# A change to a kernel

A Trainium2 kernel in raw Bass. Each change is traced through the code before it is run; then its result is given, and at the end why.

## The inputs

From the reference program:

~~~python
kernel_name = 'mk_flamingo_gated_d4_seqx_r8_9b8439'
~~~

The reference program's inputs, by name, type and shape:

~~~text
x: float32 [4, 256, 128]
ctx_1024: float32 [4, 256, 128]
g_xattn: float32 [4]
g_ffn: float32 [4]
L0_xattn_Wq: float32 [128, 128]
L0_xattn_bq: float32 [128]
L0_xattn_Wk: float32 [128, 128]
L0_xattn_bk: float32 [128]
L0_xattn_Wv: float32 [128, 128]
L0_xattn_bv: float32 [128]
L0_xattn_Er: float32 [256, 8]
L0_ffn_gate_w: float32 [2, 128]
L0_ffn_w1: float32 [2, 128, 512]
L0_ffn_b1: float32 [2, 512]
L0_ffn_w2: float32 [2, 512, 128]
L0_ffn_b2: float32 [2, 128]
L0_ffn_sw1: float32 [128, 512]
L0_ffn_sb1: float32 [512]
L0_ffn_sw2: float32 [512, 128]
L0_ffn_sb2: float32 [128]
L1_ffn_gate_w: float32 [6, 128]
L1_ffn_gate_b: float32 [6]
L1_ffn_ew1: float32 [6, 128, 128]
L1_ffn_ew2: float32 [6, 128, 128]
L1_ffn_ew3: float32 [6, 128, 128]
L1_ffn_fc1: float32 [128, 128]
L1_ffn_fc2: float32 [128, 128]
L1_ffn_fc3: float32 [128, 128]
L2_xattn_igate_kernel: float32 [384, 4]
L2_xattn_igate_bias: float32 [4]
L2_xattn_fgate_kernel: float32 [384, 4]
L2_xattn_fgate_bias: float32 [4]
L2_xattn_rms_scale: float32 [32]
L2_ffn_wg: float32 [8, 128]
L2_ffn_w1: float32 [8, 256, 128]
L2_ffn_w3: float32 [8, 256, 128]
L2_ffn_w2: float32 [8, 128, 256]
L3_xattn_W_Q: float32 [16, 128, 8]
L3_xattn_W_K: float32 [16, 128, 8]
L3_xattn_W_V: float32 [16, 128, 8]
L3_xattn_g_w: float32 [128, 128]
L3_xattn_g_b: float32 [128]
L3_xattn_out_w: float32 [128, 128]
L3_xattn_out_b: float32 [128]
L3_ffn_router_w: float32 [4, 128, 4]
L3_ffn_router_b: float32 [4, 4]
L3_ffn_ln_g: float32 [4, 4, 128]
L3_ffn_ln_b: float32 [4, 4, 128]
L3_ffn_w1: float32 [4, 4, 128, 512]
L3_ffn_b1: float32 [4, 4, 512]
L3_ffn_w2: float32 [4, 4, 512, 128]
L3_ffn_b2: float32 [4, 4, 128]
~~~

## The kernel

This version passes the check below. Parts that the changes do not touch are left out, as marked.

~~~python
from contextlib import ExitStack
import numpy as np
import concourse.bass as bass
from concourse import mybir
F32 = mybir.dt.float32
BF16 = mybir.dt.bfloat16
ALU = mybir.AluOpType
ACT = mybir.ActivationFunctionType
AX = mybir.AxisListType.X
P = 128
D = 128
S = 256
T = 4
HALF = T * P
NB = HALF // S
H = 16
HD = D // H
MH = 4
MD = D // MH
NEG = -1e30
F0 = 512 // P
E1, E2, E3, L3 = 6, 8, 4, 4
# ... lines 23 to 25 left out
RUNS_A = ((0, 1), (0, 1), (0, 2), (1, 2))
RUNS_B = ((0, 3), (0, 2), (0, 1))
NSTACK = HD * len(PARTS_A)
SEGMENTS = [("att0", 0), ("att0", 1), ("ffn0", 0), ("ffn0", 1), ("att1", 0), ("ffn1", 0), ("att1", 1),
            ("ffn1", 1), ("att2", 0), ("att2", 1), ("ffn2", 0), ("ffn2", 1), ("att3", 0), ("att3", 1)]
# ... lines 31 to 41 stand in the diff
        ("att3", 1): [("body1", "att3", 1), ("body2", "att3", 1), ("head", "moe0", 0)],
        ("moe0", 0): [("body1", "moe0", 0), ("tail", "att3", 1), ("body2", "moe0", 0), ("head", "moe0", 1)],
    }
    out = [("head",) + segments[0]]
    for k, seg in enumerate(segments):
        before = segments[k - 1] if k else None
        after = segments[k + 1] if k + 1 < len(segments) else None
        if seg in special:
            out += [s for s in special[seg] if s[1:] in segments]
            continue
        early = before and before[0][:3] == "moe"
        if early:
            out += [("tail",) + before]
        out += [("body1",) + seg]
        if before and before[0] != "att1" and not early:
            out += [("tail",) + before]
        if after:
            out += [("head",) + after]
        out += [("body2",) + seg]
    if segments[-1][0] != "moe3" and segments[-1][0] != "att1":
        out += [("tail",) + segments[-1]]
    return out
ROWS = {"sel": (0, MH), "b2": (32, E3), "er": (64, HD)}
def _columns(parts):
    at, n = {}, 0
    for name, w in parts:
        at[name] = (n, w)
# ... lines 69 to 89 left out
        self.n[sem.name] = self.n.get(sem.name, 0) + by
        return self.n[sem.name]
    def last(self, sem):
        return self.n[sem.name]
class Turn:
# ... lines 95 to 101 stand in the diff
    def use(ring, *label, half=None):
        bank = rings[ring][count[ring] % len(rings[ring])]
# ... lines 104 to 109 stand in the diff
            use("a", "xt"), use("d", "q"), use("d", "k"), use("d", "v")
        if kind == ("att0", "body1"):
            for c in range(16):
                use("d", "rel", c)
                if c % 2:
                    use("a", "rel", c // 2)
        if kind == ("att0", "body2"):
# ... lines 117 to 124 left out
        if kind == ("ffn0", "body1"):
            use("o", "out")
            for c in range(F0):
                use("a", "h", FFN0_ORDER[0], c)
            use("a", "masked", 0), use("a", "masked", 1)
            for c in range(F0):
                use("a", "h", FFN0_ORDER[1], c)
        if kind == ("ffn0", "body2"):
# ... lines 133 to 139 stand in the diff
            for e in body_experts(name, part):
                for c in range(CHUNKS[name]):
                    use("a", "gate", e, c), use("d", "up", e, c)
                use("o", "y", e)
        if kind == ("att2", "head"):
            use("a", "xt"), use("d", "gates")
        if kind == ("att2", "body1"):
            use("d", "cols")
# ... lines 148 to 159 left out
        if name == "att3" and part[:4] == "body":
            b = int(part == "body2")
            for p in range(H // 2):
                if (part, hf, p) == PROJECT_0:
                    use("a", "yt", half=0), use("d", "proj", half=0)
                if p % 4 == 0:
                    use("s", "outT", b, p // 4)
                    use("o", "out", b, p // 4)
                if p % 2 == 0:
                    use("a", "off", b, p // 2)
# ... lines 170 to 175 stand in the diff
        if kind == ("moe", "head"):
            use("a", "xt"), use("a", "xh"), use("d", "logits")
        if kind == ("moe", "body1"):
            use("d", "combT"), use("d", "bias")
        if name[:3] == "moe":
            for e in body_experts(name, part):
                for c in range(F0):
                    use("a", "h", e, c)
                use("o", "y", e)
    return turns
# ... lines 186 to 192 stand in the diff
PROJECT_0 = ("body2", 1, 2)
FFN0_ORDER = (2, 0, 1)
# ... lines 195 to 203 stand in the diff
        def sem(name):
            return stack.enter_context(nc.semaphore(name))
        X = sb("X", [P, 2, T, D])
        XN = sb("XN", [P, 2, T, D])
        XT = sb("XT", [P, 2, HALF])
        CT = sb("CT", [P, 2, HALF])
        CX = sb("CX", [P, 2, T, D])
# ... lines 211 to 217 left out
        W = sb("W", [P, max(NW0 + NW1, NW2)])
        arena = sb("arena", [P, 3 * 32 * P])
        hidden = sb("hidden", [P, 2, F0, HALF])
        q6_all = sb("q6", [64 + NSTACK, H, HALF], BF16)
        k6_all = sb("k6", [64 + NSTACK, H, HALF], BF16)
        er6_all = sb("er6", [64 + NSTACK, 384], BF16)
        q6, k6, er6 = ([t_[64 * hf:64 * hf + NSTACK] for hf in range(2)] for t_ in (q6_all, k6_all, er6_all))
# ... lines 225 to 237 left out
        sums = sb("sums", [P, 64])
# ... lines 239 to 250 left out
        def scr(at, *shape):
            return cut(scratch, at, *shape)
# ... lines 253 to 263 left out
        ident = sm("ident")
        addmask = sm("addmask")
        w0, w1, w2 = W[:, 0:NW0], W[:, NW0:NW0 + NW1], W[:, 0:NW2]
        relD = arena[:, 0:2 * 32 * P].rearrange("p (c i) -> p c i", i=P)
        relO = arena[:, 2 * 32 * P:3 * 32 * P].rearrange("p (c i) -> p c i", i=P)
        w3 = [arena[:, s * NW3:(s + 1) * NW3] for s in range(2)]
        def spare(at, *shape):
            return cut(arena, 2 * NW3 + at, *shape)
# ... lines 272 to 274 left out
        outT = [flat[:, 2304 + 512 * s:2816 + 512 * s] for s in range(2)]
        fval = scr(0, HALF)
        ftmp = scr(512, HALF)
        parts = [scratch[:, 1024 + 768 * s:1024 + 768 * (s + 1)].bitcast(BF16).rearrange("p (c t) -> p c t", c=3)
                 for s in range(2)]
# ... lines 280 to 287 stand in the diff
        negrun = [scratch[0:MH, 2560 + 512 * hf:3072 + 512 * hf] for hf in range(2)]
        decay = [scr(3584 + 768 * s, NB, 3 * P) for s in range(2)] + \
                [spare(1024 + 768 * s, NB, 3 * P) for s in range(2)]
        cmat = [scr(5120 + 384 * s, 3 * P) for s in range(2)]
        mout = spare(0, T, MH, MD)
        msq = spare(512, T, MH, MD)
# ... lines 294 to 309 left out
        w0_loaded, w1_loaded, w2_loaded = sem("w0_loaded"), sem("w1_loaded"), sem("w2_loaded")
        w3_loaded = [sem(f"w3_loaded{s}") for s in range(2)]
# ... lines 312 to 318 left out
        stacked_k = [sem(f"stacked_k{h}") for h in range(2)]
        stacked_q = [sem(f"stacked_q{h}") for h in range(2)]
        norm_done = [sem(f"norm_done{h}") for h in range(2)]
# ... lines 322 to 325 left out
        score_filled, score_drained = sem("score_filled"), sem("score_drained")
        out_filled, out_drained = sem("out_filled"), sem("out_drained")
# ... lines 328 to 331 left out
        prod_ready, prod_used = sem("prod_ready"), sem("prod_used")
        headvar_ready, headsqrt_ready = sem("headvar_ready"), sem("headsqrt_ready")
        shifted1, expd1 = sem("shifted1"), sem("expd1")
        av1_ready, av1_used = sem("av1_ready"), sem("av1_used")
# ... lines 336 to 342 left out
        xe_ready = sem("xe_ready")
        step = sem("dve_step")
        astep = sem("act_step")
        x_done = [sem(f"x_done{h}") for h in range(2)]
        out_stored = sem("out_stored")
# ... lines 348 to 354 stand in the diff
        @block.sync
        def _(sp):
            seen = Tally()
            cut = SMALL["rms"][0]
            mask = SMALL["addmask"][0]
            xv = x_in.rearrange("(h t p) d -> h p t d", h=2, p=P)
            cv = ctx_in.rearrange("(h t p) d -> h p t d", h=2, p=P)
            for hf in range(2):
                sp.dma_start(X[:, hf, :, :], xv[hf]).then_inc(x_loaded[hf], 16)
                if hf == 0:
                    sp.dma_start(small[:, 0:mask], small_in[:, 0:mask]).then_inc(small_loaded, 16)
                sp.dma_start(CT[:, hf, :], ctxT_in[:, hf * HALF:(hf + 1) * HALF]).then_inc(ctxT_loaded[hf], 16)
            sp.dma_start(small[:, mask:cut], small_in[:, mask:cut]).then_inc(mask_loaded, 16)
            n_parts = 0
            def restack(kind, hf, dst, runs, loaded):
                nonlocal n_parts
                buf = n_parts % 2
                n_parts += 1
                sp.wait_ge(parts_ready, n_parts)
                sp.dma_start(stage[kind, hf].rearrange("c p t -> p c t"), parts[buf]).then_inc(parts_out[buf], 16)
                sp.wait_ge(parts_out[buf], seen(parts_out[buf], 16))
                src = stage[kind, hf].rearrange("c (e h) t -> (c e) h t", e=HD)
                at = 0
                for first, n in runs:
                    sp.dma_start(dst[at:at + HD * n, :, :], src[HD * first:HD * (first + n), :, :]).then_inc(loaded, 16)
                    at += HD * n
            for hf in range(2):
                if hf == 0:
                    sp.wait_ge(er_parts, 1)
                for r, c in enumerate(PARTS_B):
                    sp.dma_start(er6[hf][HD * r:HD * (r + 1), :], erp[:, c, :]).then_inc(er_stacked[hf], 16)
                restack("q0", hf, q6[hf], RUNS_A, stacked_q[hf])
                restack("k0", hf, k6[hf], RUNS_B, stacked_k[hf])
                if hf == 0:
                    sp.dma_start(small[:, cut:], small_in[:, cut:]).then_inc(rest_loaded, 16)
                    sp.dma_start(w0, w0_in).then_inc(w0_loaded, 16)
# ... lines 391 to 409 stand in the diff
                sp.dma_start(ov[hf], X[:, hf, :, :]).then_inc(out_stored, 16)
            sp.wait_ge(out_stored, 32)
        @block.gpsimd
        def _(pool):
            seen = Tally()
# ... lines 415 to 423 left out
            for hf in range(2):
                rsqrt(T)
            for part, name, hf in steps:
                if (part, name, hf) in (("scores", "att1", 0), ("body1", "ffn1", 0)):
# ... lines 428 to 438 stand in the diff
                if (part, name, hf) == ("body2", "att3", 1):
                    rsqrt(T)
                    rsqrt(T)
                if (part, name, hf) == ("tail", "att3", 0):
                    continue
                if (part, name) == ("tail", "att3"):
                    rsqrt(T)
                if part == "tail" and name != "moe3":
# ... lines 447 to 454 left out
        def _(act):
# ... lines 456 to 458 left out
            def drain(turn, dst, func=ACT.Copy, **kw):
                act.wait_ge(act_filled, turn.filled)
# ... lines 461 to 473 left out
            for part, name, hf in steps:
# ... lines 475 to 481 left out
                if name == "att0" and part == "body1":
                    for c in range(8):
                        turn = at["a", "rel", c]
                        act.wait_ge(act_filled, turn.filled)
# ... lines 486 to 488 left out
                if name == "att0" and part == "body2":
                    for i in range(NB * H + 4):
                        if i < NB * H:
# ... lines 492 to 495 left out
                            act.activation(pr_[:, P:3 * P], BANK[turn.bank][:, P:3 * P], ACT.Exp,
                                           bias=negmax[:, i % 4, 1:2]).then_inc(score_drained, 1)
# ... lines 498 to 512 left out
                if (part, name, hf) in (("body2", "ffn0", 1), ("scores", "att1", 1)):
                    sc1 = sc1_of[int(name == "att1")]
                    act.wait_ge(shifted1, seen(shifted1))
                    act.activation(sc1, sc1, ACT.Exp, scale=HD ** -0.5).then_inc(expd1, 1)
# ... lines 517 to 535 left out
                if name == "att2" and part[:4] == "body":
# ... lines 537 to 544 left out
                    act.wait_ge(score_filled, turn.filled)
                    act.activation(outT[g], BANK[turn.bank], ACT.Copy).then_inc(score_drained, 1)
# ... lines 547 to 552 left out
                if name == "att3" and part[:4] == "body":
                    b = int(part == "body2")
                    for g in range(H // 4):
                        if (part, hf, 2 * g) == PROJECT_0:
                            drain(turns["att3", 0, "a", "yt"], turned[:, 0, :])
# ... lines 558 to 560 left out
                        if g >= 2:
                            turn = at["s", "outT", b, g - 2]
                            act.wait_ge(score_filled, turn.filled)
                            act.activation(outT[g - 2], BANK[turn.bank], ACT.Copy).then_inc(score_drained, 1)
# ... lines 565 to 583 left out
        def _(pe):
            seen = Tally()
            def mm(dst, lhsT, rhs, start, stop=False, turn=False):
                return pe.matmul(dst, lhsT, rhs, start=start, stop=stop, is_transpose=turn or None,
                                 skip_group_check=True)
            def bank(turn, drained):
                if turn.free:
                    pe.wait_ge(drained, turn.free)
                return BANK[turn.bank]
# ... lines 593 to 597 left out
            def tokens(turn, lhsT, rhs, n, ring=(dve_drained, dve_filled)):
# ... lines 599 to 601 left out
                last.then_inc(ring[1], 1)
            def feats(turn, w, rhs, drained, filled):
                mm(bank(turn, drained), w, rhs, start=True, stop=True).then_inc(filled, 1)
            def inputs(name, hf, at):
                pe.wait_ge(norm_done[hf], NORM[name])
                turn_tiles(at["a", "xt"], XN[:, hf, :, :])
            def second(turn, n, w2_, slot, ready, count, first=True, close=True):
                b_ = BANK[turn.bank] if not first else bank(turn, out_drained)
                pe.wait_ge(ready, count)
                for t in range(T):
                    for c in range(n):
                        last = mm(b_[:, t * P:(t + 1) * P], hidden[:, slot, c, t * P:(t + 1) * P], w2_(c),
                                  start=(first and t == 0 and c == 0), stop=(c == n - 1))
                if close:
                    last.then_inc(out_filled, 1)
            def ffn_weights(name):
# ... lines 618 to 623 stand in the diff
                tokens(turns[name, hf, "d", "logits"], XT[:, hf, :], sm("g3w")[:, l * E3:(l + 1) * E3], E3)
            def project(hf):
                yt = turns["att3", hf, "a", "yt"]
                pe.wait_ge(y3_ready, seen(y3_ready))
                turn_tiles(yt, y3)
                pe.wait_ge(act_drained, yt.drained)
                tokens(turns["att3", hf, "d", "proj"], turned[:, hf, :], sm("row"), D)
            def blocks_turned(turn, src, ring):
                b_ = bank(turn, out_drained)
                pe.wait_ge(*ring)
                for k in range(4):
                    last = mm(b_[:, k * P:(k + 1) * P], src[:, k * P:(k + 1) * P], ident, start=(k == 0), stop=True, turn=True)
                last.then_inc(out_filled, 1)
            def clear(turn, drained):
                mm(bank(turn, drained), zeros[:, 0:P], zeros[:, :], start=True)
            pe.wait_ge(small_loaded, 16)
            for part, name, hf in steps:
# ... lines 641 to 648 left out
                if name == "att0" and part == "body1":
                    pe.wait_ge(er_stacked[hf], 16 * len(PARTS_B))
                    pe.wait_ge(stacked_q[hf], 16 * len(RUNS_A))
# ... lines 652 to 666 left out
                if name == "att0" and part == "body2":
                    pe.wait_ge(stacked_k[hf], 16 * len(RUNS_B))
                    pe.wait_ge(dve_drained, at["d", "rel", 15].drained)
                    pe.wait_ge(act_drained, at["a", "rel", 7].drained)
                    for i in range(NB * H + 6):
                        if i < NB * H:
                            b, h = divmod(i, H)
                            s_ = bank(at["s", "scores", i], score_drained)
# ... lines 675 to 679 left out
                            mm(s_[:, P:3 * P], q6[hf][:, h, q0 + P:q0 + S], k6[hf][:, h, q0:q0 + S], start=False,
                               stop=True).then_inc(score_filled, 1)
                        if 2 <= i < NB * H + 2:
                            n = i - 2
                            pt = bank(at["d", "probs", n], dve_drained)
                            pe.wait_ge(score_drained, at["s", "scores", n].drained)
# ... lines 686 to 689 left out
                        if 3 <= i < NB * H + 3:
# ... lines 691 to 700 left out
                            o_, c0 = BANK[turn.bank][32 * (h % 4):32 * (h % 4) + HD + 1, :], S * (h // 4 % 2)
# ... lines 702 to 709 left out
                if name == "ffn0":
# ... lines 711 to 726 left out
                    if part == "body1":
                        o_ = bank(at["o", "out"], out_drained)
# ... lines 729 to 737 left out
                        first(0, turned[:, 0, :])
                        then(0)
                    if part == "body2":
                        pe.wait_ge(act_drained, at["a", "masked", 1].drained)
                        first(1, turned[:, 1, :])
# ... lines 743 to 754 stand in the diff
                    def down(e):
                        g = e if name == "ffn2" else FFN1_ORDER[e]
                        second(at["o", "y", e], C, lambda c: wd[:, g, c, :], e % 2, dve_drained,
                               at["d", "up", e, C - 1].drained)
                    if part == "head":
                        inputs(name, hf, at)
                        pe.wait_ge(act_drained, at["a", "xt"].drained)
                        if name == "ffn1":
                            tokens(at["d", "logits"], XT[:, hf, :], sm("g1w"), E1)
                        else:
                            tokens(at["d", "logits"], XT[:, hf, :], sm("g2w"), E2)
                    if part == "body1" and hf == 0:
                        pe.wait_ge(w1_loaded if name == "ffn1" else w2_loaded, 16)
                    for e in body_experts(name, part):
                        g = e if name == "ffn2" else FFN1_ORDER[e]
# ... lines 770 to 778 stand in the diff
                    pe.wait_ge(act_drained, at["a", "xt"].drained)
                    gw = sm("mgw").rearrange("p (k m) -> p k m", k=3)
                    b_ = bank(at["d", "gates"], dve_drained)
                    mm(b_[0:64, :], gw[:, 0, :], XT[:, hf, :], start=True)
                    mm(b_[0:64, :], gw[:, 1, :], CT[:, hf, :], start=False)
                    mm(b_[0:64, :], gw[:, 2, :], CT[:, hf, :], start=False, stop=True).then_inc(dve_filled, 1)
                if name == "att2" and part[:4] == "body":
# ... lines 786 to 798 left out
                    def values(h, b):
                        turn = at["s", "outT", g]
                        if (h, b) == (2 * g, 0):
                            clear(turn, score_drained)
                        pe.wait_ge(dve_drained, at["d", "scores", h, b].drained)
                        c_ = cmat[b]
                        o_, c0 = BANK[turn.bank][64 * (h % 2):64 * (h % 2) + MD + 1, :], S * b
                        mm(o_[:, c0:c0 + S], V33[:, hf, 2 * b, h, :], c_[:, 0:S], start=False)
                        last = mm(o_[:, c0 + P:c0 + S], V33[:, hf, 2 * b + 1, h, :], c_[:, S:S + P], start=False, stop=True)
                        if (h, b) == (2 * g + 1, NB - 1):
                            last.then_inc(score_filled, 1)
                    def rows(h):
                        mm(bank(at["d", "rows", h], dve_drained), sel[:, h, :], negrun[hf], start=True, stop=True)\
# ... lines 812 to 815 left out
                    for h in body_heads(part):
                        hs = slice(MD * h, MD * (h + 1))
                        for b in range(NB):
                            b_ = bank(at["d", "scores", h, b], dve_drained)
# ... lines 820 to 833 left out
                    blocks_turned(at["o", "out", g], outT[g], (score_drained, turn.drained))
# ... lines 835 to 843 left out
                if name == "att3" and part[:4] == "body":
                    if part == "body1":
                        pe.wait_ge(stacked_k[hf], 2 * 16 * len(RUNS_B))
                        pe.wait_ge(stacked_q[hf], 2 * 16 * len(RUNS_A))
                    def retained(b, p_):
                        turn = at["s", "outT", b, p_ // 4]
                        if p_ % 4 == 0:
                            clear(turn, score_drained)
                        pe.wait_ge(dve_drained, at["d", "diag", b, p_].drained)
                        pe.wait_ge(act_drained, at["a", "off", b, p_ // 2].drained)
                        for k in range(2):
# ... lines 855 to 858 left out
                            o_, c0 = BANK[turn.bank][32 * (h % 4):32 * (h % 4) + HD, :], S * (h // 4 % 2)
# ... lines 860 to 862 left out
                        if p_ % 4 == 3:
                            last.then_inc(score_filled, 1)
                    def token_major(b, g):
                        turn = at["s", "outT", b, g]
                        blocks_turned(at["o", "out", b, g], outT[g], (score_drained, turn.drained))
# ... lines 868 to 895 left out
                if name[:3] == "moe":
# ... lines 897 to 903 left out
                    if part == "head":
                        if l == 0 and hf == 0:
                            pe.wait_ge(score_drained, turns["scores drained"])
                        pe.wait_ge(norm_done[hf], NORM[name])
# ... lines 908 to 911 left out
                    if part == "body1" and hf == 0:
                        pe.wait_ge(w3_loaded[l % 2], 16 * (l // 2 + 1))
# ... lines 914 to 935 left out
        def _(dve):
            seen = Tally()
            def settle(last):
                last.then_inc(step, 1)
                dve.wait_ge(step, seen(step))
# ... lines 941 to 967 left out
            def bc(ap, shape, axis):
                return ap.unsqueeze(axis).broadcast_to(shape)
            def take(turn):
                dve.wait_ge(dve_filled, turn.filled)
# ... lines 972 to 997 left out
            def top2_of_softmax(comb, E):
# ... lines 999 to 1007 left out
                dve.tensor_tensor(K, K, bc(rs4[:, 0:T], [P, T, E], 2), ALU.subtract).then_inc(logits_ready, 1)
            def softmax_weights(comb, E):
                n = T * E
                dve.wait_ge(weights_ready, seen(weights_ready))
                settle(dve.tensor_scalar(pr[:, 0:n], pr[:, 0:n], 0.5, 0.5, ALU.mult, ALU.add))
                return dve.tensor_tensor(comb[:, 0:n], comb[:, 0:n], pr[:, 0:n], ALU.mult)
            def residual(name, hf, src, tiles=slice(0, T)):
                g = GATE[name]
                return dve.scalar_tensor_tensor(X[:, hf, tiles, :], src, TG[:, g:g + 1], X[:, hf, tiles, :],
                                                ALU.mult, ALU.add)
            def distance_scores(hf, distances):
                sc1 = sc1_of[hf]
# ... lines 1020 to 1029 stand in the diff
                if stage == 0:
                    last = dve.tensor_scalar(row[3], fg, 0.0, None, ALU.min)
                elif stage == 1:
                    begin()
                    dve.wait_ge(flog_ready, hf + 1)
# ... lines 1035 to 1046 left out
                else:
                    begin()
                    dve.tensor_tensor(row[0], row[0], row[3], ALU.add).then_inc(emarg_ready, 1)
# ... lines 1050 to 1053 left out
            def mlstm_values(g, hf):
                n_ = sums[:, 0:T * MH].rearrange("p (t h) -> p t h", t=T)[:, :, 2 * g:2 * g + 2]
                turn = turns["att2", hf, "o", "out", g]
                dve.wait_ge(out_filled, turn.filled)
                o_ = BANK[turn.bank].rearrange("p (t k e) -> p t k e", t=T, k=2)
# ... lines 1059 to 1061 left out
                dve.tensor_tensor(mout[:, :, 2 * g:2 * g + 2, :], o_[:, :, :, 0:MD], bc(n_, [P, T, 2, MD], 3),
                                  ALU.mult).then_inc(out_drained, 1)
                dve.wait_ge(out_drained, turn.drained)
            def begin():
                dve.wait_ge(step, seen.last(step))
            def mlstm_norm(stage, hf):
# ... lines 1068 to 1076 left out
                elif stage == 2:
                    begin()
                    dve.tensor_scalar(VE[:, 0:T * MH], flat_n, 1.0 / MD, 1e-6, ALU.mult, ALU.add).then_inc(var_ready, 1)
# ... lines 1080 to 1093 left out
            def retention_norm(stage, hf):
# ... lines 1095 to 1097 left out
                if stage == 0:
                    dve.wait_ge(out_drained, turns["att3", hf, "o", "out", 1, 1].drained)
# ... lines 1100 to 1132 left out
            def projected(stage, hf):
                x, xn, xh = X[:, hf, :, :], XN[:, hf, :, :], XH[:, hf, :, :]
                turn = turns["att3", hf, "d", "proj"]
                if stage == 0:
                    dve.wait_ge(y3_ready, hf + 1)
                    dve.tensor_tensor(gates3[hf], take(turn).rearrange("p (t d) -> p t d", t=T),
                                      bc(sm("rob"), [P, T, D], 1), ALU.add).then_inc(dve_drained, 1)
# ... lines 1140 to 1149 left out
                if stage == 9:
                    last.then_inc(norm_done[hf], 1)
# ... lines 1152 to 1154 left out
            def norm_beside(stage, *work):
# ... lines 1156 to 1162 left out
                elif stage == 3:
                    last.then_inc(norm_done[h2], 1)
# ... lines 1165 to 1182 left out
            for hf in range(2):
                dve.wait_ge(x_loaded[hf], 16)
                layernorm(X[:, hf, :, :], XN[:, hf, :, :]).then_inc(norm_done[hf], 1)
# ... lines 1186 to 1193 left out
            for part, name, hf in steps:
                at = {k[2:]: v for k, v in turns.items() if k[:2] == (name, hf)}
                if name == "att0" and part == "head":
                    turn = at["d", "q"]
                    drained(dve.tensor_scalar(fval, take(turn), sm("bq"), HD ** -0.5, ALU.add, ALU.mult), turn)
                    split(fval, parts_ready)
                    turn = at["d", "k"]
                    drained(dve.tensor_scalar(fval, take(turn), sm("bk"), None, ALU.add), turn)
# ... lines 1202 to 1218 left out
                if name == "att0" and part == "body2":
                    def finish(g):
                        b, g2 = divmod(g, 2)
                        turn = at["o", "out", g]
                        dve.wait_ge(out_filled, turn.filled)
                        o_ = BANK[turn.bank].rearrange("p (c t a e) -> p c t a e", c=2, t=2, a=4)
                        inv = sums[:, 0:16].rearrange("p (c t a) -> p c t a", c=2, t=2)
# ... lines 1226 to 1231 left out
                        last.then_inc(out_drained, 1)
                    for i in range(NB * H + 2):
                        if i < NB * H:
                            turn = at["s", "scores", i]
                            dve.wait_ge(score_filled, turn.filled)
# ... lines 1237 to 1245 left out
                    dve.wait_ge(out_drained, at["o", "out", 3].drained)
                    settle(residual(name, hf, pad))
                if name == "ffn0" and part == "head":
# ... lines 1249 to 1257 left out
                    dve.tensor_tensor(msk[hf][1], XN[:, hf, :, :], msk[hf][0], ALU.subtract).then_inc(masked_ready, 1)
                    seen(masked_ready)
                if name == "ffn0" and part == "body2":
                    turn = at["o", "out"]
                    dve.wait_ge(out_filled, turn.filled)
                    residual(name, hf, BANK[turn.bank].rearrange("p (t d) -> p t d", t=T)).then_inc(out_drained, 1)
                    dve.wait_ge(out_drained, turn.drained)
                if part == "scores":
                    if hf == 0:
                        dve.wait_ge(ctx_loaded, 32)
                        distance_scores(hf, range(H))
                    sc1 = sc1_of[hf]
                    mx = sums[:, 0:T * H].rearrange("p (t h) -> p t h", t=T)
# ... lines 1271 to 1293 stand in the diff
                    comb = combs[hf]
                if name in ("ffn1", "ffn2") and part == "head":
                    turn = at["d", "logits"]
                    K = lg[:, 0:T * R].rearrange("p (t e) -> p t e", t=T)
                    src = take(turn)[:, 0:T * R].rearrange("p (t e) -> p t e", t=T)
                    if name == "ffn1":
                        dve.tensor_tensor(K, src, bc(sm("g1b"), [P, T, R], 1), ALU.add).then_inc(dve_drained, 1)
# ... lines 1301 to 1307 left out
                if name in ("ffn1", "ffn2") and part[:4] == "body":
# ... lines 1309 to 1316 left out
                    def gather(e):
                        turn = at["o", "y", e]
                        dve.wait_ge(out_filled, turn.filled)
# ... lines 1320 to 1331 left out
                        last.then_inc(out_drained, 1)
                        dve.wait_ge(out_drained, turn.drained)
                    if (name, hf, part) == ("ffn1", 0, "body1"):
                        distance_scores(1, range(0, 1))
                    for e in body_experts(name, part):
                        product(e)
                        if (name, e) == ("ffn2", 0):
# ... lines 1339 to 1345 stand in the diff
                        if (name, hf, part) == ("ffn2", 0, "body1"):
# ... lines 1347 to 1352 stand in the diff
                        mlstm_norm(5, 1)
                    if part == "body2":
                        gather(E - 1)
                        settle(residual(name, hf, acc))
                if name == "att2" and part == "head":
                    turn = at["d", "gates"]
                    drained(dve.tensor_scalar(grow, take(turn)[0:64, :], sm("mgb", 64), None, ALU.add), turn)
# ... lines 1360 to 1364 left out
                if name == "att2" and part[:4] == "body":
                    def exponents(h):
# ... lines 1367 to 1376 left out
                        dve.engine_nop().then_inc(dexp_in, 1)
# ... lines 1378 to 1402 left out
                if name == "att3" and part == "head":
# ... lines 1404 to 1418 left out
                    dve.tensor_tensor(gates3[hf], take(turn).rearrange("p (t d) -> p t d", t=T),
                                      bc(sm("rgb"), [P, T, D], 1), ALU.add).then_inc(dve_drained, 1)
                    dve.wait_ge(dve_drained, turn.drained)
                    dve.engine_nop().then_inc(gate3_in, 1)
                if name == "att3" and part[:4] == "body":
                    def collect(b, g):
                        turn = at["o", "out", b, g]
                        dve.wait_ge(out_filled, turn.filled)
                        o_ = BANK[turn.bank].rearrange("p (c t a e) -> p c t a e", c=2, t=2, a=4)
# ... lines 1428 to 1430 left out
                        last.then_inc(out_drained, 1)
                    b = int(part == "body2")
                    for p_ in range(H // 2):
                        turn = at["d", "diag", b, p_]
                        dve.tensor_tensor(diag[p_ % 2].rearrange("p a b i -> p (a b) i"),
                                          take(turn).rearrange("p (a i) -> p a i", a=4),
                                          bc(sm("keep"), [P, 4, P], 1), ALU.mult).then_inc(dve_drained, 1)
# ... lines 1438 to 1449 left out
                if name[:3] == "moe":
# ... lines 1451 to 1454 left out
                    def expert_input(e):
                        if e >= 2:
                            dve.wait_ge(act_filled, at["a", "h", e - 2, F0 - 1].filled)
                        k = l * E3 + e
                        dve.tensor_scalar(xe[e % 2], turned[:, hf, :], sm("lng")[:, k:k + 1], sm("lnb")[:, k:k + 1],
                                          ALU.mult, ALU.add).then_inc(xe_ready, 1)
                if name[:3] == "moe" and part == "head":
# ... lines 1462 to 1468 left out
                    drained(dve.tensor_tensor(K, src, rb, ALU.add), turn)
# ... lines 1470 to 1483 left out
                if name[:3] == "moe" and part[:4] == "body":
                    def gather(e):
                        turn = at["o", "y", e]
                        dve.wait_ge(out_filled, turn.filled)
# ... lines 1488 to 1491 left out
                        last.then_inc(out_drained, 1)
                        dve.wait_ge(out_drained, turn.drained)
# ... lines 1494 to 1501 left out
                    if part == "body2":
                        gather(E3 - 1)
                        if l == L3 - 1:
                            residual(name, hf, znew).then_inc(x_done[hf], 1)
                if part == "tail" and (name, hf) not in NORM_BESIDE.values():
                    if name == "att3":
                        if hf == 1:
                            for stage in range(10):
                                projected(stage, 1)
                    elif name[:3] != "moe":
                        if name == "att2":
                            begin()
# ... lines 1514 to 1519 stand in the diff
    c["addmask"] = np.concatenate([np.where(i >= j, 0.0, NEG), np.zeros((P, P))], 1)
    e = np.arange(8)
    c["low"] = np.broadcast_to((e[None, :] < e[:, None]).reshape(1, 64), (P, 64))
    sel = np.zeros((P, MH, P))
# ... lines 1524 to 1526 left out
    half = HD // 2
# ... lines 1528 to 1546 left out
        at, w = columns[name]
# ... lines 1548 to 1551 left out
def layout(i):
# ... lines 1553 to 1593 left out
    w2 = pack(W2, NW2, {
        "w1": i["L2_ffn_w1"].transpose(2, 0, 1), "w3": i["L2_ffn_w3"].transpose(2, 0, 1),
        "w2": i["L2_ffn_w2"].transpose(2, 0, 1).reshape(I2, P, E2, D).transpose(1, 2, 0, 3)})
    w3 = np.stack([pack(W3, NW3, {
# ... lines 1598 to 1611 left out
~~~

## The check

Each version is built for the chip and then run in the instruction-level simulator with its race detector on. The run must end, and the outputs must be finite and agree with the reference within bounds. A version can fail by a data race, a semaphore race, a deadlock, NaN or inf, wrong values, a read of memory that it has not written, or a refusal by the build. The simulator fills memory that was never written with NaN and refuses most reads of bytes that still belong to an earlier tile.

## Change 1, to the kernel above

~~~diff
--- before.py
+++ after.py
@@ -31,11 +31,12 @@
 SEGMENTS += [(f"moe{l}", hf) for l in range(L3) for hf in range(2)]
 def steps_of(segments):
     special = {
+        ("att0", 0): [("head", "att0", 1), ("body1", "att0", 0), ("body2", "att0", 0)],
         ("ffn0", 1): [("body1", "ffn0", 1), ("tail", "ffn0", 0), ("scores", "att1", 0), ("body2", "ffn0", 1)],
         ("att1", 0): [("body1", "att1", 0), ("body2", "att1", 0), ("tail", "att1", 0), ("head", "ffn1", 0),
                       ("tail", "ffn0", 1)],
-        ("ffn1", 0): [("body1", "ffn1", 0), ("body2", "ffn1", 0), ("scores", "att1", 1)],
-        ("att1", 1): [("body1", "att1", 1), ("body2", "att1", 1), ("tail", "att1", 1), ("head", "ffn1", 1),
+        ("ffn1", 0): [("body1", "ffn1", 0), ("scores", "att1", 1), ("body2", "ffn1", 0)],
+        ("att1", 1): [("body2", "att1", 1), ("tail", "att1", 1), ("head", "ffn1", 1),
                       ("tail", "ffn1", 0)],
         ("att2", 1): [("body1", "att2", 1), ("body2", "att2", 1), ("tail", "att2", 0), ("head", "ffn2", 0)],
         ("ffn2", 0): [("body1", "ffn2", 0), ("body2", "ffn2", 0), ("tail", "att2", 1), ("head", "ffn2", 1)],
@@ -95,7 +96,7 @@
     def __init__(self, bank, n, free):
         self.bank, self.filled, self.drained, self.free = bank, n, n, free
 def plan(steps):
-    rings = {"a": [0, 1], "d": [2, 3], "s": [4, 5], "o": [6, 7]}
+    rings = {"a": [0, 1], "d": [2, 3], "s": [4, 5, 7], "o": [6]}
     count = {r: 0 for r in rings}
     turns = {}
     last = {}
@@ -104,6 +105,7 @@
         count[ring] += 1
         turns[(name, hf if half is None else half, ring) + label] = Turn(bank, count[ring], last.get((ring, bank), 0))
         last[ring, bank] = count[ring]
+        return turns[(name, hf if half is None else half, ring) + label]
     for part, name, hf in steps:
         kind = (name[:3] if name[:3] == "moe" else name, part)
         if kind == ("att0", "head"):
@@ -133,7 +135,9 @@
             for c in range(F0):
                 use("a", "h", FFN0_ORDER[2], c)
         if kind == ("att1", "body1"):
-            use("o", "out")
+            use("s", "out")
+        if (part, name, hf) == ("body2", "ffn1", 0):
+            turns["att1", 1, "s", "out"] = use("s", "beside")
         if name in ("ffn1", "ffn2"):
             if part == "head":
                 use("a", "xt"), use("d", "logits")
@@ -170,6 +174,8 @@
                 use("d", "diag", b, p)
         if kind == ("att3", "tail") and hf == 1:
             use("a", "yt"), use("d", "proj")
+        if (part, name, hf) == ("body1", "ffn0", 0):
+            rings["s"], rings["o"] = [4, 5], [6, 7]
         if (part, name, hf) == ("head", "moe0", 0):
             rings["a"] = rings["a"] + rings["s"]
             turns["scores drained"] = count["s"]
@@ -186,7 +192,9 @@
 def body_experts(name, part):
     n = EXPERTS.get(name, E3)
     return {"body1": range(0, (n + 1) // 2), "body2": range((n + 1) // 2, n)}.get(part, range(0))
-DISTANCES = (range(1, 3), range(3, 5), range(5, 7), range(7, 9), range(9, 11), range(11, 13), range(13, H))
+DISTANCES = {0: range(1, 4), 1: range(4, 7), 2: range(7, 11), 3: range(11, H)}
+VALUE_DISTANCES = {4: range(0, 5), 5: range(5, 10), 6: range(10, H)}
+OWN_DISTANCES = (range(2, H, 3), ())
 NORM_BESIDE = {("body1", "att0", 1): ("att0", 0), ("body1", "ffn1", 1): ("ffn1", 0), ("body1", "att2", 0): ("ffn1", 1),
                ("body2", "att2", 1): ("att2", 0), ("body2", "ffn2", 0): ("att2", 1),
                ("body1", "ffn2", 1): ("ffn2", 0), ("body1", "att3", 0): ("ffn2", 1)}
@@ -195,9 +203,11 @@
 EXPERTS = {"ffn1": E1 + 1, "ffn2": E2}
 CHUNKS = {"ffn1": 1, "ffn2": I2}
 FFN1_ORDER = (6, 0, 1, 2, 3, 4, 5)
+def shared(hf):
+    return [dl for dl in range(H) if dl not in OWN_DISTANCES[hf]]
 def body_heads(part):
     return range(0, MH // 2) if part == "body1" else range(MH // 2, MH)
-def build(nc, x_in, ctx_in, ctxT_in, small_in, w0_in, w1_in, w2_in, w3_in, out):
+def build(nc, x_in, ctx_in, ctxT_in, small_in, w0_in, w1_in, w2_in, w3_in, out, segments=SEGMENTS):
     with ExitStack() as stack:
         def sb(name, shape, dt=F32):
             return stack.enter_context(nc.sbuf_tensor(name, shape, dt))
@@ -280,8 +290,9 @@
         pad = scr(2560, T, D)
         msk = [[scr(1024 * hf + 512 * s, T, D) for s in range(2)] for hf in range(2)]
         sc1_of = [spare(1024 * hf, T, H, H) for hf in range(2)]
-        prod1 = [spare(2048 + 512 * s, T, D) for s in range(3)]
         sprod = [scr(2560 + 512 * s, T, D) for s in range(4)]
+        own = scr(4608, T, D)
+        prod1 = [spare(2048 + 512 * s, T, D) for s in range(3)] + sprod
         acc = spare(3584, T, D)
         grow = scratch[0:64, 0:512]
         row = [scratch[0:MH, 512 * (1 + s):512 * (2 + s)] for s in range(4)]
@@ -348,7 +359,7 @@
         NORM = {"att0": 1, "ffn0": 2, "att1": 3, "ffn1": 4, "att2": 5, "ffn2": 6, "att3": 7,
                 "moe0": 8, "moe1": 9, "moe2": 10, "moe3": 11}
         GATE = {"att0": 0, "att1": 1, "att2": 2, "att3": 3, "ffn0": 4, "ffn1": 5, "ffn2": 6, "moe3": 7}
-        steps = steps_of(SEGMENTS)
+        steps = steps_of(segments)
         turns = plan(steps)
         BANK = [p_[:, :] for p_ in ps]
         block = stack.enter_context(nc.Block())
@@ -391,19 +402,23 @@
                     for h2 in range(2):
                         sp.dma_start(CX[:, h2, :, :], cv[h2]).then_inc(ctx_loaded, 16)
                     sp.dma_start(w1, w1_in).then_inc(w1_loaded, 16)
+            dev = [n for n, _ in segments]
             sp.wait_ge(norm_done[1], NORM["att0"] + 1)
             for l in range(2):
                 sp.dma_start(w3[l], w3_in[l]).then_inc(w3_loaded[l], 16)
-            for hf in range(2):
-                sp.wait_ge(norm_done[hf], NORM["ffn1"] + 1)
-            sp.dma_start(w2, w2_in).then_inc(w2_loaded, 16)
-            for hf in range(2):
-                restack("k3", hf, k6[hf], RUNS_B, stacked_k[hf])
-                restack("q3", hf, q6[hf], RUNS_A, stacked_q[hf])
-            for l in range(L3 - 2):
+            if "ffn2" in dev:
                 for hf in range(2):
-                    sp.wait_ge(norm_done[hf], NORM[f"moe{l}"] + 1)
-                sp.dma_start(w3[l], w3_in[l + 2]).then_inc(w3_loaded[l], 16)
+                    sp.wait_ge(norm_done[hf], NORM["ffn1"] + 1)
+                sp.dma_start(w2, w2_in).then_inc(w2_loaded, 16)
+            if "att3" in dev:
+                for hf in range(2):
+                    restack("k3", hf, k6[hf], RUNS_B, stacked_k[hf])
+                    restack("q3", hf, q6[hf], RUNS_A, stacked_q[hf])
+            if "moe2" in dev:
+                for l in range(L3 - 2):
+                    for hf in range(2):
+                        sp.wait_ge(norm_done[hf], NORM[f"moe{l}"] + 1)
+                    sp.dma_start(w3[l], w3_in[l + 2]).then_inc(w3_loaded[l], 16)
             ov = out.rearrange("(h t p) d -> h p t d", h=2, p=P)
             for hf in range(2):
                 sp.wait_ge(x_done[hf], 1)
@@ -428,11 +443,11 @@
                     hq = int(name == "ffn1")
                     pool.wait_ge(ctx_loaded, 32)
                     pool.wait_ge(norm_done[hq], NORM["att1"])
-                    for dl in range(H):
-                        n, w = H * hq + dl, D - HD * dl
+                    for k, dl in enumerate(shared(hq)):
+                        n, w = hq * len(shared(0)) + k, D - HD * dl
                         if n >= 4:
                             pool.wait_ge(prod_used, n - 3)
-                        pool.tensor_tensor(sprod[dl % 4][:, :, 0:w], XN[:, hq, :, HD * dl:D], CX[:, hq, :, 0:w],
+                        pool.tensor_tensor(sprod[k % 4][:, :, 0:w], XN[:, hq, :, HD * dl:D], CX[:, hq, :, 0:w],
                                            ALU.mult).then_inc(prod_ready, 1)
                 if (part, name, hf) in (("body1", "att2", 1), ("body1", "ffn2", 0)):
                     rsqrt(T * MH)
@@ -618,6 +633,16 @@
                 cols, w_ = (W1, w1) if name == "ffn1" else (W2, w2)
                 return [w_[:, cols[k][0]:cols[k][0] + cols[k][1]]
                         .rearrange("p (e c f) -> p e c f", e=EXPERTS[name], c=CHUNKS[name]) for k in ("w1", "w3", "w2")]
+            def weighted(hf, distances):
+                turn = turns["att1", hf, "s", "out"]
+                o_ = BANK[turn.bank].rearrange("p (t d) -> p t d", t=T)
+                for dl in distances:
+                    if dl == 0:
+                        bank(turn, score_drained)
+                    pe.wait_ge(av1_ready, seen(av1_ready))
+                    w = D - HD * dl
+                    last = mm(o_[:, :, HD * dl:D], ident, prod1[dl % len(prod1)][:, :, 0:w], start=(dl == 0), stop=(dl == H - 1))
+                    last.then_inc(av1_used if dl < H - 1 else score_filled, 1)
             def moe_logits(name, hf):
                 l = int(name[3])
                 pe.wait_ge(act_drained, turns[name, hf, "a", "xt"].drained)
@@ -743,12 +768,7 @@
                         then(1)
                         then(2)
                 if name == "att1" and part == "body1":
-                    o_ = bank(at["o", "out"], out_drained).rearrange("p (t d) -> p t d", t=T)
-                    for dl in range(H):
-                        pe.wait_ge(av1_ready, seen(av1_ready))
-                        w = D - HD * dl
-                        last = mm(o_[:, :, HD * dl:D], ident, prod1[dl % 3][:, :, 0:w], start=(dl == 0), stop=(dl == H - 1))
-                        last.then_inc(av1_used if dl < H - 1 else out_filled, 1)
+                    weighted(hf, range(H))
                 if name in ("ffn1", "ffn2"):
                     E, C = EXPERTS[name], CHUNKS[name]
                     wg, wu, wd = ffn_weights(name)
@@ -770,9 +790,13 @@
                         for c in range(C):
                             feats(at["a", "gate", e, c], wg[:, g, c, :], XT[:, hf, :], act_drained, act_filled)
                             feats(at["d", "up", e, c], wu[:, g, c, :], XT[:, hf, :], dve_drained, dve_filled)
+                        if (name, hf) == ("ffn1", 0) and e - 1 in VALUE_DISTANCES:
+                            weighted(1, VALUE_DISTANCES[e - 1])
                         if e:
                             down(e - 1)
                     if part == "body2":
+                        if (name, hf) == ("ffn1", 0):
+                            weighted(1, VALUE_DISTANCES[E - 1])
                         down(E - 1)
                 if name == "att2" and part == "head":
                     inputs(name, hf, at)
@@ -1020,10 +1044,25 @@
                 if distances[0] == 0:
                     settle(dve.memset(sc1, NEG))
                 for dl in distances:
+                    if dl in OWN_DISTANCES[hf]:
+                        w = D - HD * dl
+                        settle(dve.tensor_tensor(own[:, :, 0:w], XN[:, hf, :, HD * dl:D], CX[:, hf, :, 0:w], ALU.mult))
+                        settle(dve.tensor_reduce(sc1[:, :, dl:H, dl], own[:, :, 0:w].rearrange("p t (h e) -> p t h e", e=HD),
+                                                 AX, ALU.add))
+                        continue
                     dve.wait_ge(prod_ready, seen(prod_ready))
-                    pb = sprod[dl % 4][:, :, 0:D - HD * dl].rearrange("p t (h e) -> p t h e", e=HD)
+                    pb = sprod[shared(hf).index(dl) % 4][:, :, 0:D - HD * dl].rearrange("p t (h e) -> p t h e", e=HD)
                     dve.tensor_reduce(sc1[:, :, dl:H, dl], pb, AX, ALU.add).then_inc(prod_used, 1)
-                dve.wait_ge(prod_used, seen(prod_used, len(distances)))
+                dve.wait_ge(prod_used, seen(prod_used, sum(dl not in OWN_DISTANCES[hf] for dl in distances)))
+            def weighted(hf, distances):
+                cx, sc1 = CX[:, hf, :, :], sc1_of[hf]
+                for dl in distances:
+                    w = D - HD * dl
+                    if dl >= len(prod1):
+                        dve.wait_ge(av1_used, (H - 1) * hf + dl - len(prod1) + 1)
+                    dve.tensor_tensor(prod1[dl % len(prod1)][:, :, 0:w].rearrange("p t (h e) -> p t h e", e=HD),
+                                      cx[:, :, 0:w].rearrange("p t (h e) -> p t h e", e=HD),
+                                      bc(sc1[:, :, dl:H, dl], [P, T, H - dl, HD], 3), ALU.mult).then_inc(av1_ready, 1)
             def mlstm_gates(stage, hf):
                 fg, ig = grow[32:32 + MH, :], grow[0:MH, :]
                 batches = [slice(b * S, (b + 1) * S) for b in range(NB)]
@@ -1271,23 +1310,19 @@
                     settle(dve.tensor_reduce(mx, sc1, AX, ALU.max))
                     dve.tensor_tensor(sc1, sc1, bc(mx, [P, T, H, H], 3), ALU.subtract).then_inc(shifted1, 1)
                     dve.wait_ge(expd1, seen(expd1))
-                    settle(dve.tensor_reduce(mx, sc1, AX, ALU.add))
-                    settle(dve.reciprocal(mx, mx))
-                    settle(dve.tensor_tensor(sc1, sc1, bc(mx, [P, T, H, H], 3), ALU.mult))
                 if name == "att1" and part == "body1":
-                    cx, sc1 = CX[:, hf, :, :], sc1_of[hf]
-                    for dl in range(H):
-                        w = D - HD * dl
-                        if dl >= 3:
-                            dve.wait_ge(av1_used, (H - 1) * hf + dl - 2)
-                        dve.tensor_tensor(prod1[dl % 3][:, :, 0:w].rearrange("p t (h e) -> p t h e", e=HD),
-                                          cx[:, :, 0:w].rearrange("p t (h e) -> p t h e", e=HD),
-                                          bc(sc1[:, :, dl:H, dl], [P, T, H - dl, HD], 3), ALU.mult).then_inc(av1_ready, 1)
+                    weighted(hf, range(H))
                 if name == "att1" and part == "body2":
-                    turn = at["o", "out"]
-                    dve.wait_ge(out_filled, turn.filled)
-                    residual(name, hf, BANK[turn.bank].rearrange("p (t d) -> p t d", t=T)).then_inc(out_drained, 1)
-                    dve.wait_ge(out_drained, turn.drained)
+                    inv = sums[:, 0:T * H].rearrange("p (t h) -> p t h", t=T)
+                    settle(dve.tensor_reduce(inv, sc1_of[hf], AX, ALU.add))
+                    settle(dve.reciprocal(inv, inv))
+                    turn = at["s", "out"]
+                    dve.wait_ge(score_filled, turn.filled)
+                    dve.tensor_tensor(own.rearrange("p t (h e) -> p t h e", e=HD),
+                                      BANK[turn.bank].rearrange("p (t h e) -> p t h e", t=T, e=HD),
+                                      bc(inv, [P, T, H, HD], 3), ALU.mult).then_inc(score_drained, 1)
+                    dve.wait_ge(score_drained, turn.drained)
+                    settle(residual(name, hf, own))
                 if name in ("ffn1", "ffn2"):
                     E, C = EXPERTS[name], CHUNKS[name]
                     R = E1 if name == "ffn1" else E2
@@ -1339,7 +1374,8 @@
                             settle(softmax_weights(comb, R))
                         norm_beside(e % 4, part, name, hf)
                         if (name, hf) == ("ffn1", 0):
-                            distance_scores(1, DISTANCES[e])
+                            if e in DISTANCES:
+                                distance_scores(1, DISTANCES[e])
                         if (name, hf, part) == ("ffn1", 1, "body2"):
                             mlstm_gates(2 * (e - 4), 0)
                             mlstm_gates(2 * (e - 4) + 1, 0)
@@ -1347,6 +1383,8 @@
                             if e == 0:
                                 mlstm_norm(0, 1)
                             mlstm_norm(e + 1, 1)
+                        if (name, hf) == ("ffn1", 0) and e in VALUE_DISTANCES:
+                            weighted(1, VALUE_DISTANCES[e])
                         if e:
                             gather(e - 1)
                     if (name, hf, part) == ("ffn2", 0, "body1"):
@@ -1514,6 +1552,9 @@
                         layernorm(X[:, hf, :, :], XN[:, hf, :, :]).then_inc(norm_done[hf], 1)
                     elif name != "moe3":
                         layernorm(znew, XH[:, hf, :, :]).then_inc(norm_done[hf], 1)
+            if segments[-1] != SEGMENTS[-1]:
+                for hf in range(2):
+                    dve.engine_nop().then_inc(x_done[hf], 1)
 def tables():
     j, i = np.arange(P)[:, None], np.arange(P)[None, :]
     c = {"ident": np.eye(P), "ones": np.ones((P, P)), "keep": i >= j}
~~~

### Trace

1. Hunks in order, no judgement.
- `steps_of`: `("head","att0",1)` now precedes `("body1","att0",0)`; `("scores","att1",1)` moves ahead of `("body2","ffn1",0)`; `("body1","att1",1)` is gone.
- `plan`: ring "s" starts as [4,5,7] and "o" as [6]; both are reset after `("body1","ffn0",0)`; `use` returns its turn; att1's output moves from "o" to "s", with an alias made at `("body2","ffn1",0)`.
- Constants: `DISTANCES`, `VALUE_DISTANCES`, `OWN_DISTANCES`, `shared`; a `segments` argument.
- Buffers: `own` at scratch 4608..5120; `prod1` grows to 7 slots, the last four being `sprod`.
- sync: guards on `dev`.
- gpsimd: products over `shared(hq)`, index `n = hq*11 + k`.
- PE: `weighted`, interleaved into ffn1 half 0.
- DVE: own distances, `weighted`, normalisation moved to att1 body2, `engine_nop` under a segment test.

2. Sync guards and the nop. With the default `SEGMENTS`, "ffn2", "att3" and "moe2" are all in `dev`, so the same DMAs are issued. `segments[-1] != SEGMENTS[-1]` is false. Nothing changes.

3. Head of att0 half 1 earlier. `inputs` waits `norm_done[1] >= 1`, which DVE raises before the step loop. XT, q6 and k6 are per half. Does DVE's second head wait on `parts_out` while sync is stuck? Sync first needs `er_parts`, whose increment is on left-out lines; the verdict cannot rest on it. The sync order q0, k0, q0, k0 still matches the DVE order.

4. Ring "s" with three banks in att0. The printed scores take 32 turns per half. If they are the ring's only turns (part of plan's att0 body2 is left out), counts run 1..64 over banks 4,5,7. Middle trip i=10: bank 5, free = turn 8, i.e. score 7. PE at iteration 9 already waited `score_drained` for n=7, so no new stall.

Does one more score in flight break `negmax[:, i % 4]`? Score i filled now implies score i-3 drained; the slot needs i-4, which is covered. For `pr_`, PE issues the reads for n=i-3 in iteration i-1, before score i, exactly as the old program order did.

5. Ring "o" with one bank. Groups g are eight scores apart, and `finish(g-1)` must precede the blocks of g. PE needs `out_drained` one group back instead of two. The call places of `finish` are left out; DVE's loop runs only 2 past the scores and PE's 6 past, so a lag of a whole group does not appear in the printed bounds.

6. The ring reset. It sits after the `use("o","out")` of ffn0 half 0, so that turn takes bank 6 with its free count from att0. The first "o" use of bank 7 gets `last.get(("o",7),0)` = 0 and therefore no wait. Can it meet a live score? PE itself executed `pe.wait_ge(score_drained, at["s","scores",n].drained)` for every n up to 31 of half 1, and ACT increments after its last read, while ACT's exponential needs DVE's `negmax`. PE is past all bank 7 readers.

For "s": turn 65 (att1 half 0) gets bank 64%2=0, bank 4, free 64, the last score there. Turn 66 ("beside") gets bank 5, free 62. Both frees name the correct last user.

7. Counts on `score_drained`, which ACT and DVE now both increment. ACT gives 1..64. DVE gives 65 in att1 half 0 body2, after `score_filled` 65, which PE could raise only after waiting for 64. DVE gives 66 in att1 half 1 body2. ACT's next, 67 in att2, needs PE's att2 work, which waits for att2's norm; that follows ffn1's tail, after 66 in DVE order. The increments cannot swap. The later `turns["scores drained"]` counts the two new turns and both are drained.

8. Pool slots. Half 0 has own distances 2,5,8,11,14, so `shared(0)` has 11 entries and `shared(1)` 16. Trips: n=4, k=4, slot 0, waits `prod_used >= 1`: right. n=11, k=0, slot 0: the previous user is n=8, needing 9 consumed, yet the wait is 8. A race? The pool waits before the loop for `norm_done[1] >= 3`, set by the tail of ffn0 half 1, after DVE passed its final `wait_ge(prod_used, 11)`. So n=11,12,13 are ordered by that wait, not by the slot wait. n=15, k=4 waits 12: product 11 consumed, correct. DVE reads `shared(hf).index(dl) % 4`, the same k.

9. Does that same gate protect `sprod` from half 0's value products? `weighted(0)` puts dl 3..6 and 10..13 there; PE reads them. DVE's att1 body2 waits `score_filled` from dl=15, and the Trainium skill's TensorE page says matmuls complete in program order. Then comes the tail of ffn0 half 1, then the pool. Ordered. For half 1, DVE has consumed all 16 products (DISTANCES cover 1..15, plus `range(0,1)`) before `weighted(1)` starts.

10. Own distances. dl=2 reads XN half 0 and CX. XN's write was DVE's own; is it complete? dl=0 waited `prod_ready`, which the pool raises only after `norm_done[0] >= 3`, so yes. CX: `ctx_loaded` 32. Each write to `own` and each reduce is settled, so dl=5 cannot overwrite what dl=2 still reads. `own` overlaps `decay[1]` (4352..5120), used in att2, later; other scratch names are left out.

11. `weighted` in half 1. `VALUE_DISTANCES` 0..4, 5..9, 10..15. DVE: product(4), W0..4, gather(3), product(5), W5..9, gather(4), product(6), W10..15, gather(5), gather(6). PE: feats 4, down 3, feats 5, W0..4, down 4, feats 6, W5..9, down 5, W10..15, down 6.

Could these wait in a ring? W7 needs `av1_used >= 16`, dl 0 of half 1 (half 0 left 15): PE reaches it after feats 5, whose bank needs only product(3). W15 needs 24, dl 8: after feats 6 and down 4, which need product(4) and gather(2). gather(4) needs down 4, ahead of PE's W5..9. down 6 needs gather(4). No cycle. Slots: W9 reuses slot 2 after dl 2, right.

The start flag at dl=0 covers all 512 columns of bank 5; feats and down use other banks, so the accumulation survives the interleaving.

12. Scores moved earlier. DVE body1 of ffn1 does experts 0..3 with all distances, then scores. ACT's exponential branch is keyed on `("scores","att1",1)` and follows its body1. DVE waits `expd1` before `weighted` reads `sc1`.

13. Values. Unnormalised exponentials are at most 1, absent pairs are 0. In body2 the sum goes over the last axis of `sc1_of[hf]`, the key distance, giving [P,T,16]; the reciprocal is settled; `own = psum * inv` has one PSUM operand, then `score_drained` is waited, then the residual. Dividing after the linear sum equals the old order. `sc1_of[1]` (spare 1024..2048) misses `acc` at 3584 and `prod1` at 2048..3584. `sums` is filled again in body2, so no stale maximum is used.

14. Removed step `("body1","att1",1)`: its printed PE and DVE branches are replaced. Its old alias is filled by `turns["att1",1,"s","out"]` before the engines are traced. Whether a left-out branch keys on it is not visible.

15. Weighing. The riskiest new access is the pool's n=11..13 write into `sprod`, where the slot wait is one short; `pool.wait_ge(norm_done[hq], NORM["att1"])` closes it. The unwaited bank 7 reuse is closed by PE's own score waits. No printed line gives a fault, so the forecast is a pass, with residual doubt on the left-out scratch names and att0 lines.

Verdict before the run: it passes the check (chance of passing: 85 in 100).

### Result

The version passed the check.

## Why change 1 passed

A near version deadlocked:

~~~text
DeadlockException: Deadlock detected!
simulate(): machine quiescent with 42 timeline(s) still parked — deadlock:
  core 0 I-106: parked on SemWait { wait: SyncWait { sync_type: semaphore, id: 126, ant_name: Some("norm_done0"), wait_mode: sem_ge_imm, wait_value: Some(5), wait_reg: None }, receive_overhead_ns: 0 }
  core 0 I-231: parked on SemWait { wait: SyncWait { sync_type: semaphore, id: 128, ant_name: Some("var_ready"), wait_mode: sem_ge_imm, wait_value: Some(8), wait_reg: None }, receive_overhead_ns: 35 }
[cut]
~~~

From that version to this one (the hunks that bear on the fault; 8 others are left out):

~~~diff
--- before.py
+++ after.py
@@ -788,9 +791,11 @@
                             feats(at["a", "gate", e, c], wg[:, g, c, :], XT[:, hf, :], act_drained, act_filled)
                             feats(at["d", "up", e, c], wu[:, g, c, :], XT[:, hf, :], dve_drained, dve_filled)
-                        if (name, hf) == ("ffn1", 0) and e in VALUE_DISTANCES:
-                            weighted(1, VALUE_DISTANCES[e])
+                        if (name, hf) == ("ffn1", 0) and e - 1 in VALUE_DISTANCES:
+                            weighted(1, VALUE_DISTANCES[e - 1])
                         if e:
                             down(e - 1)
                     if part == "body2":
+                        if (name, hf) == ("ffn1", 0):
+                            weighted(1, VALUE_DISTANCES[E - 1])
                         down(E - 1)
                 if name == "att2" and part == "head":
@@ -1376,8 +1384,8 @@
                                 mlstm_norm(0, 1)
                             mlstm_norm(e + 1, 1)
+                        if (name, hf) == ("ffn1", 0) and e in VALUE_DISTANCES:
+                            weighted(1, VALUE_DISTANCES[e])
                         if e:
                             gather(e - 1)
-                        if (name, hf) == ("ffn1", 0) and e in VALUE_DISTANCES:
-                            weighted(1, VALUE_DISTANCES[e])
                     if (name, hf, part) == ("ffn2", 0, "body1"):
                         mlstm_norm(5, 1)
~~~

Change 1 could most easily break in ffn1 half 0, where PE and DVE interleave value products with experts.

In the near version PE at e=4 ran `feats`, then `weighted(1, VALUE_DISTANCES[e])`, then `down(3)`. DVE ran `product(4)`, `gather(3)`, then `weighted`. PE's `pe.wait_ge(av1_ready, seen(av1_ready))` therefore stood ahead of `down(3)`, while DVE's wait on `out_filled` in `gather(3)` stood ahead of the products that raise `av1_ready`: a cycle on every schedule.

The printed part of the message, which is cut, names neither semaphore. `norm_done0` at 5 equals `NORM["ffn1"] + 1`, the wait before w2's load, so it and `var_ready` are likely victims downstream.

This version moves DVE's `weighted` ahead of `gather(e - 1)`, and PE's to `VALUE_DISTANCES[e - 1]`, after `down(3)`. Either move alone cuts that cycle by the printed order (not run). The seven-slot waits add none: W15 needs `av1_used` 24, reached at PE's dl 8, after feats 6 and down 4.

The deciding rule is from the code: each engine's stream meets its waits in the order written, so two streams must not each wait for what the other has placed later.

On a chip. No chip run of this version is shown, and a pass in the simulator leaves that open.

The trace in hindsight. The forecast was right; step 11 decided it by writing both engine orders out and finding no cycle, exactly where the near version locked. One false detail there: "feats 5, whose bank needs only product(3)". `feats` fills two banks; the gate bank also waits `act_drained` for gate 3, and `down(3)` stands earlier on PE. No cycle follows.

The recounts hold: frees 64 and 62, 11 shared products, pool slots at n=11 to 13, W7 at 16, W15 at 24.

Steps 3, 5 and 14 left doubts on unprinted lines (`er_parts`, the calls of `finish`, branches keyed on the removed step), and steps 4 and 10 rested partly on such lines. The pass settles them for the simulator only.

To carry over. When work is interleaved into two engines' streams, write both orders side by side for one trip and check that no wait stands ahead of the work the other engine needs before it can raise that semaphore.
